# A change to a kernel

A Trainium2 kernel in raw Bass. Each change is traced through the code before it is run; then its result is given, and at the end why.

## The inputs

The reference program's inputs, by name, type and shape:

~~~text
x: float32 [3125, 128]
src: int32 [53125]
dst: int32 [53125]
edge_attr_128: float32 [53125, 128]
L0_gnn_W_fs: float32 [128, 64]
L0_gnn_b_fs: float32 [64]
L0_gnn_W_gn: float32 [128, 128]
L0_gnn_b_gn: float32 [128]
L0_gnn_W_gin: float32 [64, 128]
L0_gnn_b_gin: float32 [128]
L1_gnn_u: float32 [16, 128]
L1_gnn_W1: float32 [128, 512]
L1_gnn_b1: float32 [128]
L1_gnn_W2: float32 [128, 384]
L1_gnn_b2: float32 [128]
~~~

## The kernel

This version passes the check below. Parts that the changes do not touch are left out, as marked.

~~~python
import concourse.bass as bass
from concourse import mybir
from contextlib import ExitStack
N_NODES, N_EDGES, F, FE = 3125, 53125, 128, 64
P = 128
NT = -(-N_NODES // P)
NPAD = NT * P
TG = 4
GROUPS = [range(t, min(t + TG, NT)) for t in range(0, NT, TG)]
NG = len(GROUPS)
AHEAD = 2
LAG = 3
CH = 512
TPC = CH // P
RING = 4
RING2 = 8
NCH = -(-N_EDGES // (CH * RING2)) * RING2
EPAD = NCH * CH
HALF = EPAD // 2
NCH1 = NCH // 2
EC = EPAD // P
TPG = TPC - 1
NSPLIT = 3
SHARE = 2
PIECES = [range(NT * n // SHARE, NT * (n + 1) // SHARE) for n in range(SHARE)]
HOTS = RING2 // SHARE
NHOT = NCH // SHARE - 1
HC = EC // NCH1
ORDER = [0, 1, 4, 5, 2, 3, 6]
MID_GROUPS = [GROUPS[q] for q in ORDER]
PAIR = 2
XP = 4
XTRA = NCH1 // XP - 1
XJ = TPG - 1
XPARTS = [range(NT * n // XP, NT * (n + 1) // XP) for n in range(XP)]
EPS = 1e-5
DST_PAD = NPAD
WARM_UP = (36, 24)
MID = 2048
SKIP = 1 << 17
def gnn_program(nc, x, src1, src_hot1, src2, src_hot2, dst, edge_t, w_fs, b_fs, w_gn, b_gn, w_gin, b_gin, u, w1_t, b1,
                w2_t, b2, out):
    fp32, bf16, i32, u8 = mybir.dt.float32, mybir.dt.bfloat16, mybir.dt.int32, mybir.dt.uint8
    fp16 = mybir.dt.float16
    ALU = mybir.AluOpType
    ACT = mybir.ActivationFunctionType
    with ExitStack() as ctx:
        def sb(name, shape, dt=fp32):
            return ctx.enter_context(nc.sbuf_tensor(name, shape, dt))
        def sem(name):
            return ctx.enter_context(nc.semaphore(name))
        def sems(name, n):
            return [sem(f"{name}{i}") for i in range(n)]
        p_tab = nc.dram_tensor("p_tab", (NPAD, FE), fp32).ap()
        b_tab = nc.dram_tensor("b_tab", (NPAD, F), fp32).ap()
        same_dram = nc.dram_tensor("same_dram", (1, EPAD), u8).ap()
        max_rows = nc.dram_tensor("max_rows", (HALF + 1, 2 * FE), fp32).ap()
        seed_rows = nc.dram_tensor("seed_rows", (EPAD, F), fp32).ap()
        sum_rows = nc.dram_tensor("sum_rows", (EPAD + 1, F), fp32).ap()
        ident = sb("ident", [P, P])
        next_row = sb("next_row", [P, P])
        last_row = sb("last_row", [P, P])
        iota_f = sb("iota_f", [P, P])
        iota_i = sb("iota_i", [P, P], i32)
        iota_bf = sb("iota_bf", [P, NT, PAIR], bf16)
        node_i = sb("node_i", [P, NT], i32)
        node_f = sb("node_f", [P, NT])
        node_m = sb("node_m", [P, NT])
        ident_bf = sb("ident_bf", [P, P], bf16)
        ident_h = sb("ident_h", [P, P], fp16)
        zeros_bf = sb("zeros_bf", [P, P], bf16)
        eps = sb("eps", [P, 1])
        w0 = sb("w0", [P, FE + F])
        wgin = sb("wgin", [FE + 2, F])
        w1 = sb("w1", [P, 4, F])
        w2 = sb("w2", [P, 3, F])
        u0 = sb("u0", [P, 1])
        u0_wide = sb("u0_wide", [P, P])
        bias_p = sb("bias_p", [P, FE])
        bias_12 = sb("bias_12", [P, 2, F])
        bias_a = sb("bias_a", [P, F])
        bias_y = sb("bias_y", [P, F])
        xs = sb("xs", [P, NT, F])
        ht = sb("ht", [P, NT, F])
        stats = sb("stats", [P, NT, 6])
        mv = sb("mv", [P, NT, 2])
        std = sb("std", [P, NT])
        rstd = sb("rstd", [P, NT])
        shift = sb("shift", [P, NT])
        h = sb("h", [P, 2, TG, F])
        agg2_t = sb("agg2_t", [P, 2, 2, TG, P])
        res = agg2_t[:, 1, :, :, :]
        node_wide = agg2_t[:, :, :, :, :].rearrange("p a k t e -> p (a k t e)").bitcast(fp16)[:, 0:NT * P]
        node_wide = node_wide.rearrange("p (t e) -> p t e", t=NT)
        agg2_t = agg2_t[:, 0, :, :, :]
        p_out = sb("p_out", [P, NT, FE])
        agg1 = p_out
        carry = sb("carry", [P, FE])
        agg1_t = sb("agg1_t", [FE + 2, 2, TG, P])
        place = sb("place", [P, HALF], u8)
        same1 = place[:, :]
        ab = place[:, 0:4 * NT * 2 * F].bitcast(fp32).rearrange("p (t c) -> p t c", t=NT)
        agg2 = ab
        b_parts = place[:, 0:4 * NT * 2 * F].bitcast(bf16).rearrange("p (t c) -> p t c", t=NT)
        hot_src2 = p_out[:, :, :].rearrange("p t f -> p (t f)").bitcast(bf16).rearrange("p (t e) -> p t e", t=NT)
        dst_hi = sb("dst_hi", [P, EC], bf16)
        lo_bias = sb("lo_bias", [P, EC])
        same_row = sb("same_row", [P, EC], u8)
        same2 = sb("same2", [P, EPAD], u8)
        sizes = [2 * NT * NSPLIT * FE, 2 * 2 * NT * 2 * P, 4 * NT * FE, 2 * NT * P]
        ends = [sum(sizes[:n + 1]) for n in range(len(sizes))]
        parts, hot_src, rest, hot_x = (same2[:, e - n:e].bitcast(dt)
                                       for e, n, dt in zip(ends, sizes, (bf16, bf16, fp32, bf16)))
        hot_x = hot_x.rearrange("p (t e) -> p t e", t=NT)
        parts = parts.rearrange("p (t c) -> p t c", t=NT)
        hot_src = hot_src.rearrange("p (k t h e) -> p k t h e", k=2, t=NT, h=2)
        rest = rest.rearrange("p (t f) -> p t f", t=NT)
        src_i = sb("src_i", [P, NCH1, 2], i32)
        src_m = sb("src_m", [P, 2, 2], fp16)
        row_parts = sb("row_parts", [P, 2, NSPLIT, 2, FE], bf16)
        row_parts2 = row_parts[:, 0, :, :, :].rearrange("p s h f -> p s (h f)")
        src_x = sb("src_x", [P, XTRA], i32)
        src_mx = sb("src_mx", [P, 1], fp16)
        x_low = sb("x_low", [P, FE])
        src_i2 = sb("src_i2", [P, NHOT], i32)
        src_m2 = sb("src_m2", [P, 1], fp16)
        sign_lo = sb("sign_lo", [P, RING, HC, P], bf16)
        hot_hi = sb("hot_hi", [P, RING, HC // PAIR, NT, PAIR], bf16)
        upto = sb("upto", [P, NT])
        middle = sb("middle", [P, NT])
        seg_begin = sb("seg_begin", [P, NT])
        seg_end = sb("seg_end", [P, NT])
        seg_sign = sb("seg_sign", [P, NT])
        empty = sb("empty", [P, NT])
        sum_at_f = sb("sum_at_f", [P, NT])
        last_chunk = sb("last_chunk", [P, NG], i32)
        last_chunk_f = sb("last_chunk_f", [P, NG])
        in_upper = sb("in_upper", [P, 1 + NG])
        both_halves = sb("both_halves", [P, NG])
        step1_f = sb("step1_f", [P, NG])
        copies1 = sb("copies1", [P, NG], i32)
        copies2 = sb("copies2", [P, NG], i32)
        last_i = sb("last_i", [P, NT], i32)
        last_f = sb("last_f", [P, NT])
        upper = sb("upper", [P, NT])
        max_at_f = sb("max_at_f", [P, NT])
        seed_at_f = sb("seed_at_f", [P, NT])
        last_at = sb("last_at", [P, NT], i32)
        max_at = sb("max_at", [P, NT], i32)
        seed_at = sb("seed_at", [P, NT], i32)
        mid_i = sb("mid_i", [P, 1], i32)
        mid_f = sb("mid_f", [P, 1])
        is_mid = sb("is_mid", [P, NT])
        pick = sb("pick", [P, RING2, 2 * TPC], i32)
        rows = sb("rows", [P, RING2, TPC, F])
        edges = sb("edges", [P, RING, CH])
        dst_now, dst_before, dst_hi_i, dst_lo_i = (edges[:, k, 0:EC].bitcast(i32) for k in range(RING))
        seeds = sb("seeds", [P, RING, TPC, F])
        zeros = seeds[:, 0:2, :, :].rearrange("p k r f -> p (k r f)")
        fill = sb("fill", [P, 2, CH])
        msg = sb("msg", [P, 2, CH])
        scan = sb("scan", [P, 2, CH])
        back = sb("back", [P, RING, CH])
        ps = [ctx.enter_context(nc.psum_tensor(f"ps{i}", [P, 2 * CH], fp32)) for i in range(4)]
        bank = [ps[i // 2][:, (i % 2) * CH:(i % 2 + 1) * CH] for i in range(8)]
        hist = bank[4][:, 0:NT]
        seg_ps = bank[4][:, 2 * P:2 * P + 2 * NT]
        row_psx = bank[7][:, 0:NSPLIT * FE]
        src_psx = bank[6][:, P:P + P // 2].bitcast(fp16)
        bias_ps = bank[5][:, 0:2 * F]
        src_ps2 = bank[6][:, 0:P // 2].bitcast(fp16)
        row_ps2 = bank[7][:, 0:NSPLIT * F]
        row_ps = bank[5][:, 0:2 * NSPLIT * FE]
        src_ps = bank[6][:, 0:P].bitcast(fp16).rearrange("p (h e) -> p h e", h=2)
        x_loaded = sems("x_loaded", NG)
        w0_loaded = sem("w0_loaded")
        w12_loaded = sem("w12_loaded")
        dst_loaded = sem("dst_loaded")
        mid_loaded = sem("mid_loaded")
        s_pool = sem("s_pool")
        consts = sem("consts")
        dve_consts = sem("dve_consts")
        iota_ready = sem("iota_ready")
        bias_made = sem("bias_made")
        bias_ready = sem("bias_ready")
        u0_ready = sem("u0_ready")
        p_made = sem("p_made")
        g_made = sem("g_made")
        p_pre = sem("p_pre")
        p_relued = sem("p_relued")
        x0_added = sem("x0_added")
        a_made = sem("a_made")
        b_made = sem("b_made")
        a_ready = sem("a_ready")
        b_ready = sem("b_ready")
        split_dst = sem("split_dst")
        same_made = sem("same_made")
        same_stored = sem("same_stored")
        same1_loaded = sem("same1_loaded")
        same2_loaded = sem("same2_loaded")
        stats_done = sem("stats_done")
        var_done = sem("var_done")
        std_done = sem("std_done")
        rstd_done = sem("rstd_done")
        norm_ready = sem("norm_ready")
        h_ready = sem("h_ready")
        ht_made = sem("ht_made")
        ht_ready = sem("ht_ready")
        p_stored = sem("p_stored")
        act_warm = sem("act_warm")
        node_m_ready = sem("node_m_ready")
        node_wide_ready = sem("node_wide_ready")
        idents_ready = sem("idents_ready")
        src_loaded = sem("src_loaded")
        src2_loaded = sem("src2_loaded")
        hi_made = sem("hi_made")
        rest_made = sem("rest_made")
        mid_made = sem("mid_made")
        parts_ready = sem("parts_ready")
        staged = sem("staged")
        spread = sem("spread")
        hot_src_ready = sem("hot_src_ready")
        row_made = sem("row_made")
        staged_x = sem("staged_x")
        hotx_ready = sem("hotx_ready")
        partx_done = sem("partx_done")
        x_half = sem("x_half")
# ... lines 228 to 287 left out
        def gathers1(k, n):
            if k % XP != 1:
                return 2 * TPG * n
            return (2 * TPG - 1) * n + int(k == 1)
        def gathers2(k):
            return (TPC - 1, int(k == 0)) if k % SHARE == 0 else (TPC, 0)
        @block.sync
        def _(sp):
            x_v = x.rearrange("(t p) f -> p t f", p=P)
            def load_row(to, row, done):
                sp.dma_start(to, row.unsqueeze(0).to_broadcast([P, to.shape[-1]])).then_inc(done, 16)
# ... lines 299 to 309 left out
            sp.dma_start(src_i[:, :, :].rearrange("p g h -> p (g h)"), src_hot1).then_inc(src_loaded, 16)
            sp.dma_start(src_x[:, :], src1.rearrange("(m b) p c -> b c p m", b=XP)[1, 2 * XJ + 1, :, 1:],
                         allow_slow_non_contiguous=True).then_inc(src_loaded, 16)
            seed_blocks = seed_rows.rearrange("(g p r) f -> g p (r f)", p=P, r=2 * TPC)
            def feed1(i, k):
                g = RING * i + k
                if not (isinstance(i, int) and i == 0):
                    sp.wait_ge(got1[k], 16 * gathers1(k, i))
                sp.dma_start(pick[:, k, 0:2 * TPG], src1[bass.ds(g, 1), :, :].rearrange("o p c -> (o p) c")
                             ).then_inc(pick1_loaded[k], 16)
            def zero1(i, k):
                g = RING * i + k
                sp.dma_start(seed_blocks[bass.ds(g, 1), :, :].rearrange("o p c -> (o p) c"), zeros[:, :]
                             ).then_inc(zeroed, 16)
# ... lines 324 to 373 left out
            sp.wait_ge(row_made, NCH1)
            sp.wait_ge(partx_done, XP * XTRA)
            piece = EPAD // NG // P * P
            for q, g in enumerate(MID_GROUPS):
# ... lines 378 to 383 left out
            def pick2(i, k):
                c = RING2 * i + k
                if not isinstance(i, int):
                    each, more = gathers2(k)
                    sp.wait_ge(got2[k], 16 * (each * i + more))
                elif k < RING:
                    sp.wait_ge(got1[k], 16 * gathers1(k, NCH1 // RING))
                sp.dma_start(pick[:, k, 0:TPC], src2[bass.ds(c, 1), :, :].rearrange("o p c -> (o p) c")
                             ).then_inc(pick2_loaded[k], 16)
            def feed2(i, k):
                c, k4 = RING2 * i + k, k % RING
                if not isinstance(i, int):
                    pick2(i, k)
                if not isinstance(i, int) or k >= RING:
                    sp.wait_ge(summed, c - RING + 1)
                sp.dma_start(edges[:, k4, :], edge_t[bass.ds(c, 1), :, :].rearrange("o p c -> (o p) c")
# ... lines 400 to 426 left out
        def _(pool):
# ... lines 428 to 456 left out
            def gather1(i, k):
# ... lines 458 to 462 left out
                for j in range(TPG):
                    for half in range(2):
                        if (not isinstance(i, int) or RING * i + k > XP) and (k % XP, j, half) == (1, XJ, 1):
                            continue
                        nc.gpsimd.indirect_dma_start(
# ... lines 468 to 495 left out
            def gather2(i, k):
                c = RING2 * i + k
                pool.wait_ge(pick2_loaded[k], 16 * i + 16)
                if not isinstance(i, int):
                    pool.wait_ge(summed, c - RING2 + 1)
                pool.sem_inc(turn, 1)
                each, more = gathers2(k)
                for j in range(each + more if isinstance(i, int) else each):
                    nc.gpsimd.indirect_dma_start(
                        out=rows[:, k, j, :], out_offset=None, in_=b_tab[:, :],
                        in_offset=bass.IndirectOffsetOnAxis(ap=pick[:, k, j:j + 1], axis=0),
                    ).then_inc(got2[k], 16)
# ... lines 508 to 522 left out
            def norm_std(q, phase):
                n, g = phase * NG + q, (GROUPS, MID_GROUPS)[phase][q]
                act.wait_ge(var_done, n + 1)
                nc.scalar.activation(std[:, g.start:g.stop], mv[:, g.start:g.stop, 1], ACT.Sqrt,
                                     bias=eps[:, 0:1]).then_inc(std_done, 1)
            def relu_ht(q, phase):
                n, g = phase * NG + q, (GROUPS, MID_GROUPS)[phase][q]
                act.wait_ge(ht_made, n + 1)
                nc.scalar.activation(ht[:, g.start:g.stop, :].rearrange("p t f -> p (t f)"),
                                     bank[n % 2][:, 0:len(g) * P], ACT.Relu).then_inc(ht_ready, 1)
# ... lines 533 to 549 left out
            def store1(i, k):
                g = RING * i + k
                act.wait_ge(back1, g + 1)
                if not (isinstance(i, int) and i == 0):
                    act.wait_ge(stored1[k], 16 * i)
                nc.scalar.copy(back[:, k, :], bank[2 + k % 2]).then_inc(copied1, 1)
                act.wait_ge(copied1, g + 1)
                act.dma_start(max_chunks[bass.ds(g, 1), :, :].rearrange("o p c -> (o p) c"), back[:, k, :]
                              ).then_inc(stored1[k], 16)
            def split_row(i, k):
                g = RING * i + k
                act.wait_ge(row_made, g + 1)
                if not (isinstance(i, int) and g < 2):
                    act.wait_ge(rows_t, g - 1)
                nc.scalar.copy(row_parts[:, k % 2, :, :, :],
                               row_ps.rearrange("p (h s f) -> p s h f", h=2, s=NSPLIT)).then_inc(row_split, 1)
            def hist_signs(i, k):
                n = RING * i + k
                if not (isinstance(i, int) and i == 0):
                    act.wait_ge(hist_added, n - RING + 1)
                for j in range(HC):
                    last = nc.scalar.activation(sign_lo[:, k, j, :], iota_f[:, :], ACT.Sign,
                                                bias=lo_bias[:, bass.ds(HC * n + j, 1)])
                last.then_inc(sign_ready, 1)
# ... lines 574 to 594 left out
            def copy_agg1(q):
                m = len(MID_GROUPS[q])
                act.wait_ge(agg1_turned, q + 1)
                if q >= 2:
                    act.wait_ge(gin_done, q - 1)
                nc.scalar.copy(agg1_t[0:FE, q % 2, 0:m, :].rearrange("p t f -> p (t f)"), bank[2][0:FE, 0:m * P]
                               ).then_inc(agg1_t_ready, 1)
# ... lines 602 to 614 left out
            def relu2(i, k):
                c = RING2 * i + k
                act.wait_ge(pre_ready, c + 1)
                nc.scalar.activation(bank[2 + k % 2], msg[:, k % 2, :], ACT.Relu).then_inc(relued, 1)
            def store2(i, k):
                c, k4 = RING2 * i + k, k % RING
                act.wait_ge(back2, c + 1)
                if not (isinstance(i, int) and c < RING):
                    act.wait_ge(stored2[k4], 32 * i + 16 * (k // RING))
                nc.scalar.copy(back[:, k4, :], bank[4 + k % 2]).then_inc(copied2, 1)
                act.wait_ge(copied2, c + 1)
                act.dma_start(sum_chunks[bass.ds(c, 1), :, :].rearrange("o p c -> (o p) c"), back[:, k4, :]
                              ).then_inc(stored2[k4], 16)
            def split_row2(i, k):
                n = HOTS * i + k // SHARE
                act.wait_ge(piece_done, SHARE * (n + 1))
                if not (isinstance(n, int) and n == 0):
                    act.wait_ge(summed, SHARE * n + 1)
                nc.scalar.copy(row_parts2.rearrange("p s f -> p (s f)"), row_ps2).then_inc(row2_split, 1)
            def finish2(i, k, last=False):
                if k % SHARE == SHARE - 1 and not (last and k >= RING2 - SHARE):
                    split_row2(i, k)
                relu2(i, k)
                if not (isinstance(i, int) and i == 0 and k == 0):
                    store2(i if k else i - 1, (k - 1) % RING2)
# ... lines 640 to 642 left out
                nc.scalar.copy(b_parts[:, g.start:g.stop, 0:F], ab[:, g.start:g.stop, F:]).then_inc(b_hi_made, 1)
            for q, g in enumerate(GROUPS):
                act.wait_ge(b_rest_made, q + 1)
                nc.scalar.copy(b_parts[:, g.start:g.stop, F:2 * F], h[:, q % 2, 0:len(g), :]).then_inc(b_mid_made, 1)
            for k in range(RING2):
                finish2(0, k)
            with act.Fori(1, NCH // RING2 - 1) as i:
                for k in range(RING2):
                    finish2(i, k)
            for k in range(RING2):
                finish2(NCH // RING2 - 1, k, last=True)
            store2(NCH // RING2 - 1, RING2 - 1)
            for k in range(RING):
                act.wait_ge(stored2[k], 16 * (NCH // RING))
                act.sem_inc(copied2, 1)
            for q, g in enumerate(GROUPS):
                m = len(g)
                act.wait_ge(agg2_turned, q + 1)
                if q >= 2:
                    act.wait_ge(out_prod, q - 1)
                nc.scalar.copy(agg2_t[:, q % 2, 0:m, :].rearrange("p t f -> p (t f)"), bank[7][:, 0:m * P]
                               ).then_inc(agg2_t_ready, 1)
        @block.vector
        def _(dve):
            nc.vector.memset(fill[:, 1, CH - 1:CH], 0.0)
            nc.vector.memset(scan[:, 1, CH - 1:CH], 0.0)
            nc.vector.memset(agg1_t[FE:, :, :, :], 1.0)
            nc.vector.memset(in_upper[:, :], 0.0)
            nc.vector.memset(eps[:, :], EPS).then_inc(dve_consts, 1)
            dve.wait_ge(iota_ready, 1)
            nc.vector.tensor_scalar(node_m[:, :], node_i[:, :], MID, None, ALU.subtract).then_inc(node_m_ready, 1)
            def norm_stats(q, phase):
                n, g = phase * NG + q, (GROUPS, MID_GROUPS)[phase][q]
                for t in g:
                    last = nc.vector.bn_stats(stats[:, t, :], xs[:, t, :])
                last.then_inc(stats_done, 1)
                dve.wait_ge(stats_done, n + 1)
                for t in g:
                    last = nc.vector.bn_aggr(mv[:, t, :], stats[:, t, :])
                last.then_inc(var_done, 1)
            def norm_scale(q, phase):
                n, g = phase * NG + q, (GROUPS, MID_GROUPS)[phase][q]
                g0, g1 = g.start, g.stop
                dve.wait_ge(std_done, n + 1)
                nc.vector.reciprocal(rstd[:, g0:g1], std[:, g0:g1]).then_inc(rstd_done, 1)
                dve.wait_ge(rstd_done, n + 1)
                nc.vector.scalar_tensor_tensor(out=shift[:, g0:g1], in0=mv[:, g0:g1, 0], scalar=-1.0,
                                               in1=rstd[:, g0:g1], op0=ALU.mult, op1=ALU.mult
                                               ).then_inc(norm_ready, 1)
            def make_p(q):
                g = GROUPS[q]
                m = len(g)
                dve.wait_ge(p_made, q + 1)
                nc.vector.tensor_tensor(p_out[:, g.start:g.stop, :],
                                        bank[2 + q % LAG][:, 0:m * FE].rearrange("p (t f) -> p t f", f=FE),
                                        bias_p[:, :].unsqueeze(1).to_broadcast([P, m, FE]), ALU.add).then_inc(p_pre, 1)
                dve.wait_ge(p_pre, q + 1)
                nc.vector.tensor_scalar_max(p_out[:, g.start:g.stop, :], p_out[:, g.start:g.stop, :], 0.0
                                            ).then_inc(p_relued, 1)
            for q in range(AHEAD):
                dve.wait_ge(x_loaded[q], 16)
                norm_stats(q, 0)
                if q == 0:
                    norm_scale(0, 0)
            for q in range(NG):
                if q > 0:
                    norm_scale(q, 0)
                if q == 1:
                    dve.wait_ge(dst_loaded, 32)
                    nc.vector.tensor_tensor(same_row[:, :], dst_now[:, :], dst_before[:, :], ALU.is_equal
                                            ).then_inc(same_made, 1)
                if q + AHEAD < NG:
                    dve.wait_ge(x_loaded[q + AHEAD], 16)
                    norm_stats(q + AHEAD, 0)
                if q == LAG:
                    dve.wait_ge(w0_loaded, 16 * 3)
                if q >= LAG:
                    make_p(q - LAG)
            for q in range(NG - LAG, NG):
                make_p(q)
            dve.wait_ge(consts, 1)
            nc.vector.tensor_copy(ident_bf[:, :], ident[:, :])
            nc.vector.tensor_copy(ident_h[:, :], ident[:, :]).then_inc(idents_ready, 1)
            def stage(i, k):
                g = RING * i + k
                if not (isinstance(i, int) and g < 2):
                    dve.wait_ge(spread, g - 1)
                nc.vector.tensor_scalar(src_m[:, k % 2, :], src_i[:, bass.ds(g, 1), :].rearrange("p o h -> p (o h)"),
                                        MID, None, ALU.subtract).then_inc(staged, 1)
            def hots(i, k):
                g = RING * i + k
                dve.wait_ge(spread, g + 1)
                if not (isinstance(i, int) and g < 2):
                    dve.wait_ge(row_made, g - 1)
                nc.vector.tensor_tensor(hot_src[:, k % 2, :, :, :],
                                        src_ps.unsqueeze(1).to_broadcast([P, NT, 2, P]),
                                        node_wide[:, :, :].unsqueeze(2).to_broadcast([P, NT, 2, P]), ALU.is_equal
                                        ).then_inc(hot_src_ready, 1)
            def stage_x(n):
                if not (isinstance(n, int) and n == 0):
                    dve.wait_ge(spread, XP * (n - 1) + 2 if not (isinstance(n, int) and n == 1) else 1)
                nc.vector.tensor_scalar(src_mx[:, :], src_x[:, bass.ds(n, 1)], MID, None, ALU.subtract
                                        ).then_inc(staged_x, 1)
            def hots_x(n, b):
                g = XPARTS[b]
                dve.wait_ge(spread, XP * n + 2 if not (isinstance(n, int) and n == 0) else 1)
                if not (isinstance(n, int) and n == 0):
                    dve.wait_ge(partx_done, XP * (n - 1) + b + 1)
                nc.vector.tensor_tensor(hot_x[:, g.start:g.stop, :],
                                        src_psx.unsqueeze(1).to_broadcast([P, len(g), P]),
                                        node_wide[:, g.start:g.stop, :], ALU.is_equal).then_inc(hotx_ready, 1)
            def add_x(n, k):
                dve.wait_ge(partx_done, XP * (n + 1))
                nc.vector.tensor_copy(x_low[:, :], row_psx[:, 2 * FE:]).then_inc(x_half, 1)
                dve.wait_ge(x_half, 2 * n + 1)
                nc.vector.tensor_tensor(x_low[:, :], row_psx[:, FE:2 * FE], x_low[:, :], ALU.add).then_inc(x_half, 1)
                dve.wait_ge(x_half, 2 * n + 2)
                if not (isinstance(n, int) and XP * (n + 1) + 1 < RING):
                    dve.wait_ge(rows_t, XP * (n + 1) + 2 - RING)
                nc.vector.tensor_tensor(rows[:, (k + 1) % RING, XJ, FE:], row_psx[:, 0:FE], x_low[:, :], ALU.add
                                        ).then_inc(x_summed, 1)
            dve.wait_ge(src_loaded, 32)
            stage(0, 0)
            stage(0, 1)
            stage_x(0)
            dve.wait_ge(node_wide_ready, 1)
            hots(0, 0)
            dve.wait_ge(hi_made, 1)
            nc.vector.tensor_tensor(rest[:, :, :], p_out[:, :, :], parts[:, :, 0:FE], ALU.subtract).then_inc(rest_made, 1)
            for q, g in enumerate(GROUPS):
                dve.wait_ge(g_made, q + 1)
                dve.wait_ge(h_ready, q + 1)
                nc.vector.tensor_tensor(xs[:, g.start:g.stop, :], xs[:, g.start:g.stop, :],
                                        bank[q % 2][:, 0:len(g) * F].rearrange("p (t f) -> p t f", f=F), ALU.add
                                        ).then_inc(x0_added, 1)
                if q == NG // 2:
                    dve.wait_ge(mid_made, 1)
                    nc.vector.tensor_tensor(parts[:, :, 2 * FE:], rest[:, :, :], parts[:, :, FE:2 * FE], ALU.subtract
                                            ).then_inc(parts_ready, 1)
            nc.vector.tensor_scalar(dst_hi_i[:, :], dst_now[:, :], 7, None, ALU.arith_shift_right)
            nc.vector.tensor_scalar(dst_lo_i[:, :], dst_now[:, :], P - 1, None, ALU.bitwise_and).then_inc(split_dst, 1)
            dve.wait_ge(split_dst, 1)
            nc.vector.tensor_copy(dst_hi[:, :], dst_hi_i[:, :])
            nc.vector.tensor_scalar(lo_bias[:, :], dst_lo_i[:, :], -1.0, 0.5, ALU.mult, ALU.add)
            dve.wait_ge(iota_ready, 1)
            nc.vector.tensor_copy(iota_f[:, :], iota_i[:, :])
            nc.vector.tensor_copy(iota_bf[:, :, :], iota_i[:, 0:NT].unsqueeze(2).to_broadcast([P, NT, PAIR]))
            nc.vector.tensor_copy(node_f[:, :], node_i[:, :])
            dve.wait_ge(mid_loaded, 16)
            nc.vector.tensor_copy(mid_f[:, :], mid_i[:, :]).then_inc(split_dst, 1)
            dve.wait_ge(split_dst, 2)
            nc.vector.tensor_scalar(is_mid[:, :], node_f[:, :], mid_f[:, 0:1], None, ALU.is_equal)
            dve.wait_ge(w12_loaded, 16 * 8)
            nc.vector.tensor_copy(u0_wide[:, :], u0[:, 0:1].to_broadcast([P, P])).then_inc(u0_ready, 1)
            dve.wait_ge(bias_made, 1)
            nc.vector.tensor_tensor(bias_a[:, :], bias_ps[:, 0:F], bias_12[:, 0, :], ALU.add)
            nc.vector.tensor_tensor(bias_y[:, :], bias_ps[:, F:], bias_12[:, 1, :], ALU.add).then_inc(bias_ready, 1)
            def hist_hots(i, k):
                n, sets = RING * i + k, HC // PAIR
                if not (isinstance(i, int) and i == 0):
                    dve.wait_ge(hist_added, n - RING + 1)
                nc.vector.tensor_tensor(hot_hi[:, k, :, :, :],
                                        dst_hi[:, bass.ds(HC * n, HC)].rearrange("p (s o c) -> p s o c", s=sets, o=1)
                                        .to_broadcast([P, sets, NT, PAIR]),
                                        iota_bf[:, :, :].unsqueeze(1).to_broadcast([P, sets, NT, PAIR]),
                                        ALU.is_equal).then_inc(hot_ready, 1)
            def scan1(i, k):
                g = RING * i + k
                peeled = isinstance(i, int) and i == 0
                if not peeled or k > 0:
                    dve.wait_ge(scanned1, g)
                if not peeled or k >= 2:
                    dve.wait_ge(back1, g - 1)
                dve.wait_ge(rows_t, g + 1)
                nc.vector.tensor_tensor_scan(scan[:, k % 2, :], same1[:, bass.ds(CH * g, CH)], bank[k % 2],
                                             scan[:, (k + 1) % 2, CH - 1:CH], ALU.mult, ALU.max
                                             ).then_inc(scanned1, 1)
            for k in range(RING):
                hist_hots(0, k)
            hots_x(0, 0)
            hots(0, 1)
            stage(0, 2)
            dve.wait_ge(same1_loaded, 32)
            def work1(i, k, ahead=True):
                g, per = RING * i + k, RING // XP
                looped = not isinstance(i, int)
                if ahead:
                    hist_hots(i + 1, k)
                scan1(i, k)
                if k % XP == 0 and (looped or 0 < g <= XP * XTRA):
                    add_x(per * i + k // XP - 1, k)
                if ahead or k + 2 < RING:
                    hots(i + (k + 2) // RING, (k + 2) % RING)
                if looped or g + 1 < XP * XTRA:
                    hots_x(per * i + (k + 1) // XP, (k + 1) % XP)
                if k % XP == XP // 2 and (looped or g // XP + 1 < XTRA):
                    stage_x(per * i + k // XP + 1)
                if ahead or k + 3 < RING:
                    stage(i + (k + 3) // RING, (k + 3) % RING)
            for k in range(RING):
                work1(0, k)
            with dve.Fori(1, NCH1 // RING - 2) as i:
                for k in range(RING):
                    work1(i, k)
            for k in range(RING):
                work1(NCH1 // RING - 2, k)
            step = [0]
            def link(ins):
                step[0] += 1
                ins.then_inc(seg_step, 1)
                dve.wait_ge(seg_step, step[0])
            def take_counts():
                dve.wait_ge(hist_done, 1)
                link(nc.vector.tensor_copy(seg_sign[:, :], hist))
            def place_segments():
                whole = NG - 1
                dve.wait_ge(seg_moved, 1)
                link(nc.vector.tensor_tensor_scan(upto[:, :], zeros_bf[:, 0:NT], seg_ps[:, NT:], 0.0, ALU.add, ALU.add))
                link(nc.vector.scalar_tensor_tensor(out=middle[:, :], in0=seg_ps[:, NT:], scalar=-0.5, in1=upto[:, :],
                                                    op0=ALU.mult, op1=ALU.add))
                nc.vector.scalar_tensor_tensor(out=seg_begin[:, :], in0=seg_ps[:, 0:NT], scalar=0.5, in1=middle[:, :],
                                               op0=ALU.mult, op1=ALU.add)
                link(nc.vector.scalar_tensor_tensor(out=seg_end[:, :], in0=seg_sign[:, :], scalar=0.5, in1=middle[:, :],
                                                    op0=ALU.mult, op1=ALU.add))
                nc.vector.tensor_tensor(empty[:, :], seg_begin[:, :], seg_end[:, :], ALU.is_equal)
                link(nc.vector.tensor_scalar(last_f[:, :], seg_end[:, :], -1.0, 0.0, ALU.add, ALU.max))
                nc.vector.tensor_copy(last_i[:, :], last_f[:, :])
                link(nc.vector.tensor_scalar(upper[:, :], last_f[:, :], float(HALF), float(1 - EPAD), ALU.is_ge, ALU.mult))
                nc.vector.tensor_scalar(last_chunk[:, 0:whole], last_i[:, TG - 1:NT - 1:TG], CH.bit_length() - 1, None,
                                        ALU.arith_shift_right)
                nc.vector.tensor_scalar(last_chunk[:, whole:], last_i[:, NT - 1:], CH.bit_length() - 1, None,
                                        ALU.arith_shift_right)
                link(nc.vector.scalar_tensor_tensor(out=max_at_f[:, :], in0=last_f[:, :], scalar=2.0, in1=upper[:, :],
                                                    op0=ALU.mult, op1=ALU.add))
                nc.vector.tensor_copy(last_chunk_f[:, :], last_chunk[:, :])
                link(nc.vector.scalar_tensor_tensor(out=max_at_f[:, :], in0=empty[:, :], scalar=float(2 * HALF),
                                                    in1=max_at_f[:, :], op0=ALU.mult, op1=ALU.max))
                nc.vector.tensor_scalar(in_upper[:, 1:], last_chunk_f[:, :], float(NCH1), None, ALU.is_ge)
                nc.vector.scalar_tensor_tensor(out=sum_at_f[:, :], in0=empty[:, :], scalar=float(EPAD),
                                               in1=last_f[:, :], op0=ALU.mult, op1=ALU.max)
                link(nc.vector.scalar_tensor_tensor(out=seed_at_f[:, :], in0=empty[:, :], scalar=float(SKIP),
                                                    in1=seg_begin[:, :], op0=ALU.mult, op1=ALU.add))
                nc.vector.tensor_tensor(both_halves[:, :], in_upper[:, 1:], in_upper[:, 0:NG], ALU.subtract)
                link(nc.vector.scalar_tensor_tensor(out=step1_f[:, :], in0=in_upper[:, 1:], scalar=float(-NCH1),
                                                    in1=last_chunk_f[:, :], op0=ALU.mult, op1=ALU.add))
                link(nc.vector.scalar_tensor_tensor(out=step1_f[:, :], in0=both_halves[:, :], scalar=float(NCH1 - 1),
                                                    in1=step1_f[:, :], op0=ALU.mult, op1=ALU.max))
                nc.vector.tensor_copy(max_at[:, :], max_at_f[:, :])
                nc.vector.tensor_copy(last_at[:, :], sum_at_f[:, :])
                nc.vector.tensor_copy(seed_at[:, :], seed_at_f[:, :])
                nc.vector.tensor_scalar(copies2[:, :], last_chunk_f[:, :], float(RING + 1), None, ALU.add)
                nc.vector.tensor_scalar(copies1[:, :], step1_f[:, :], float(RING + 1), None, ALU.add
                                        ).then_inc(rows_known, 1)
            for k in range(RING):
                work1(NCH1 // RING - 1, k, ahead=False)
                if k == 0:
                    take_counts()
                if k == 1:
                    place_segments()
            dve.wait_ge(carry_loaded, 16)
            def clean_agg1(q):
                g = MID_GROUPS[q]
                dve.wait_ge(agg_got[ORDER[q]], 16 * len(g))
                for t in g:
                    last = nc.vector.scalar_tensor_tensor(out=agg1[:, t, :], in0=carry[:, :], scalar=is_mid[:, t:t + 1],
                                                          in1=agg1[:, t, :], op0=ALU.mult, op1=ALU.max)
                last.then_inc(agg1_ready, 1)
            def add_gin(q):
                g0, g1 = MID_GROUPS[q].start, MID_GROUPS[q].stop
                dve.wait_ge(gin_done, q + 1)
                nc.vector.tensor_tensor(xs[:, g0:g1, :], xs[:, g0:g1, :],
                                        bank[3][:, 0:(g1 - g0) * F].rearrange("p (t f) -> p t f", f=F), ALU.add
                                        ).then_inc(x1_ready, 1)
                dve.wait_ge(x1_ready, q + 1)
            def norm(q):
                n = NG + q
                norm_scale(q, 1)
                dve.wait_ge(norm_ready, n + 1)
                dve.wait_ge(ht_made, n - 1)
                for j, t in enumerate(MID_GROUPS[q]):
                    last = nc.vector.tensor_scalar(h[:, n % 2, j, :], xs[:, t, :], rstd[:, t:t + 1], shift[:, t:t + 1],
                                                   ALU.mult, ALU.add)
                last.then_inc(h_ready, 1)
            dve.wait_ge(x0_added, NG)
            clean_agg1(0)
            for q in range(AHEAD):
                clean_agg1(q + 1)
                add_gin(q)
                norm_stats(q, 1)
                norm(q)
            for q in range(NG):
                g0, g1 = MID_GROUPS[q].start, MID_GROUPS[q].stop
                if q + AHEAD < NG:
                    add_gin(q + AHEAD)
                    norm_stats(q + AHEAD, 1)
                if q + AHEAD + 1 < NG:
                    clean_agg1(q + AHEAD + 1)
                dve.wait_ge(a_made, q + 1)
                nc.vector.tensor_tensor(ab[:, g0:g1, 0:F], bank[5][:, 0:(g1 - g0) * F].rearrange("p (t f) -> p t f", f=F),
                                        bias_a[:, :].unsqueeze(1).to_broadcast([P, g1 - g0, F]), ALU.add
                                        ).then_inc(a_ready, 1)
                if q + AHEAD < NG:
                    norm(q + AHEAD)
            def fill2(i, k):
                c = RING2 * i + k
                peeled = isinstance(i, int) and i == 0
                dve.wait_ge(seeds_t, c + 1)
                if not peeled or k > 0:
                    dve.wait_ge(filled2, c)
                nc.vector.tensor_tensor_scan(fill[:, k % 2, :], same2[:, bass.ds(CH * c, CH)], bank[k % 2],
                                             fill[:, (k + 1) % 2, CH - 1:CH], ALU.mult, ALU.add
                                             ).then_inc(filled2, 1)
            def join2(i, k):
                c = RING2 * i + k
                peeled = isinstance(i, int) and i == 0
                dve.wait_ge(summed, c + 1)
                dve.wait_ge(filled2, c + 1)
                if not peeled or k >= 2:
                    dve.wait_ge(scanned2, c - 1)
                nc.vector.tensor_tensor(msg[:, k % 2, :], fill[:, k % 2, :], bank[2 + k % 2], ALU.add
                                        ).then_inc(pre_ready, 1)
            def scan2(i, k):
                c = RING2 * i + k
                peeled = isinstance(i, int) and i == 0
                dve.wait_ge(relued, c + 1)
                if not peeled or k > 0:
                    dve.wait_ge(scanned2, c)
                if not peeled or k >= 2:
                    dve.wait_ge(back2, c - 1)
                nc.vector.tensor_tensor_scan(scan[:, k % 2, :], same2[:, bass.ds(CH * c, CH)], bank[2 + k % 2],
                                             scan[:, (k + 1) % 2, CH - 1:CH], ALU.mult, ALU.add
                                             ).then_inc(scanned2, 1)
            def stage2(n):
                if not (isinstance(n, int) and n == 0):
                    dve.wait_ge(spread2, n)
                nc.vector.tensor_scalar(src_m2[:, :], src_i2[:, bass.ds(n, 1)], MID, None, ALU.subtract
                                        ).then_inc(staged2, 1)
            def hots2(i, k):
                c, g = RING2 * i + k, PIECES[k % SHARE]
                dve.wait_ge(spread2, HOTS * i + k // SHARE + 1)
                if not (isinstance(i, int) and c < SHARE):
                    dve.wait_ge(piece_done, c - SHARE + 1)
                nc.vector.tensor_tensor(hot_src2[:, g.start:g.stop, :],
                                        src_ps2.unsqueeze(1).to_broadcast([P, len(g), P]),
                                        node_wide[:, g.start:g.stop, :], ALU.is_equal).then_inc(hot2_ready, 1)
            def work2(i, k, last=False):
                fill2(i, k)
                if not (isinstance(i, int) and i == 0 and k == 0):
                    scan2(i if k else i - 1, (k - 1) % RING2)
                join2(i, k)
                if not (last and k + 1 >= RING2 - SHARE):
                    hots2(i + (k + 1) // RING2, (k + 1) % RING2)
                if k % SHARE == 0 and not (last and k >= RING2 - 2 * SHARE):
                    stage2(HOTS * i + k // SHARE + 1)
            dve.wait_ge(src2_loaded, 16)
            stage2(0)
            for q in range(NG + 1):
                if q < NG:
                    g0, g1 = GROUPS[q].start, GROUPS[q].stop
                    dve.wait_ge(b_hi_made, q + 1)
                    if q >= 2:
                        dve.wait_ge(b_parts_ready, q - 1)
                    nc.vector.tensor_tensor(h[:, q % 2, 0:g1 - g0, :], ab[:, g0:g1, F:], b_parts[:, g0:g1, 0:F],
                                            ALU.subtract).then_inc(b_rest_made, 1)
                if q == 0:
                    dve.wait_ge(b_stored, 16 * NG)
                if q > 0:
                    g0, g1 = GROUPS[q - 1].start, GROUPS[q - 1].stop
                    dve.wait_ge(b_mid_made, q)
                    dve.wait_ge(b_rest_made, min(q + 1, NG))
                    nc.vector.tensor_tensor(b_parts[:, g0:g1, 2 * F:3 * F], h[:, (q - 1) % 2, 0:g1 - g0, :],
                                            b_parts[:, g0:g1, F:2 * F], ALU.subtract).then_inc(b_parts_ready, 1)
            hots2(0, 0)
            dve.wait_ge(same2_loaded, 16 * NG)
            for k in range(RING2):
                work2(0, k)
            with dve.Fori(1, NCH // RING2 - 1) as i:
                for k in range(RING2):
                    work2(i, k)
            for k in range(RING2):
                work2(NCH // RING2 - 1, k, last=True)
            scan2(NCH // RING2 - 1, RING2 - 1)
            for q in range(NG):
                g0, g1 = GROUPS[q].start, GROUPS[q].stop
                m = g1 - g0
                dve.wait_ge(out_prod, q + 1)
                nc.vector.tensor_tensor(res[:, q % 2, 0:m, :],
                                        bank[q][:, 0:m * F].rearrange("p (t f) -> p t f", f=F),
                                        bias_y[:, :].unsqueeze(1).to_broadcast([P, m, F]), ALU.add).then_inc(out_pre, 1)
                dve.wait_ge(out_pre, q + 1)
                nc.vector.scalar_tensor_tensor(out=xs[:, g0:g1, :].rearrange("p t f -> p (t f)"),
# ... lines 1034 to 1037 left out
        def _(pe):
            def turn_h(q, phase):
                n = phase * NG + q
                pe.wait_ge(h_ready, n + 1)
                if n >= 2:
                    pe.wait_ge(ht_ready, n - 1)
                for j in range(len((GROUPS, MID_GROUPS)[phase][q])):
                    last = nc.tensor.transpose(bank[n % 2][:, j * P:(j + 1) * P], h[:, n % 2, j, :], ident[:, :])
                last.then_inc(ht_made, 1)
            def times(to, g, weights, made, stop=True):
                w = weights.shape[-1]
                for j, t in enumerate(g):
                    last = nc.tensor.matmul(to[:, j * w:(j + 1) * w], ht[:, t, :], weights, start=True, stop=stop)
                last.then_inc(made, 1)
            def warm_up(n):
                for _ in range(n):
                    nc.tensor.matmul(bank[7][:, 0:P], zeros_bf[:, :], zeros_bf[:, :], start=True, stop=True)
# ... lines 1055 to 1066 left out
            def spread_src(i, k, x=None):
# ... lines 1068 to 1073 left out
                elif g > 0:
                    pe.wait_ge(hotx_ready, min(max(g - 1, 1), XP * XTRA))
                for half in range(2):
                    last = nc.tensor.transpose(src_ps[:, half, :],
# ... lines 1078 to 1082 left out
            def part_x(n, b):
                pe.wait_ge(hotx_ready, XP * n + b + 1)
                if b == 0 and not (isinstance(n, int) and n == 0):
                    pe.wait_ge(x_summed, n)
                for t in XPARTS[b]:
                    last = nc.tensor.matmul(row_psx, hot_x[:, t, :], parts[:, t, :], start=(t == 0), stop=(t == NT - 1))
                last.then_inc(partx_done, 1)
# ... lines 1090 to 1099 left out
            def make_rows(i, k):
                g = RING * i + k
                pe.wait_ge(hot_src_ready, g + 1)
                if not (isinstance(i, int) and g < 1):
                    pe.wait_ge(row_split, g)
                for half in range(2):
                    for t in range(NT):
                        last = nc.tensor.matmul(row_ps[:, half * NSPLIT * FE:(half + 1) * NSPLIT * FE],
                                                hot_src[:, k % 2, t, half, :], parts[:, t, :],
                                                start=(t == 0), stop=(t == NT - 1))
                last.then_inc(row_made, 1)
            def hist_set(i, k):
                pe.wait_ge(hot_ready, RING * i + k + 1)
                pe.wait_ge(sign_ready, RING * i + k + 1)
                for j in range(HC):
                    last = nc.tensor.matmul(hist, sign_lo[:, k, j, :], hot_hi[:, k, j // PAIR, :, j % PAIR],
                                            start=False, stop=False)
                last.then_inc(hist_added, 1)
            def seg_products():
                pe.wait_ge(seg_step, 1)
                pe.wait_ge(s_pool, 5)
                nc.tensor.matmul(seg_ps[:, 0:NT], next_row[:, :], seg_sign[:, :], start=True, stop=True)
                nc.tensor.matmul(seg_ps[:, NT:], last_row[:, :], seg_sign[:, :], start=True, stop=True
                                 ).then_inc(seg_moved, 1)
            def turn1(i, k, ahead=True):
                g, per = RING * i + k, RING // XP
                looped = not isinstance(i, int)
                peeled = isinstance(i, int) and i == 0
                pe.wait_ge(got1[k], 16 * gathers1(k, i + 1))
                if k % XP == 1 and (looped or g > XP):
                    pe.wait_ge(x_summed, per * i + k // XP)
                if not peeled or k >= 2:
                    pe.wait_ge(scanned1, g - 1)
                for j in range(TPG):
# ... lines 1134 to 1138 left out
                last.then_inc(rows_t, 1)
                if ahead or k + 2 < RING:
                    spread_src(i + (k + 2) // RING, (k + 2) % RING,
                               x=per * i + (k + 1) // XP if k % XP == XP - 1 and (looped or (g + 1) // XP < XTRA) else None)
                if ahead:
                    hist_set(i + 1, k)
                elif k == 1:
                    seg_products()
                if ahead or k + 1 < RING:
                    make_rows(i + (k + 1) // RING, (k + 1) % RING)
                if looped or g < XP * XTRA:
                    part_x(per * i + k // XP, k % XP)
                pe.wait_ge(scanned1, g + 1)
                if not peeled or k >= 2:
                    pe.wait_ge(copied1, g - 1)
                for j in range(TPC):
# ... lines 1155 to 1176 left out
            def turn_agg1(q):
                pe.wait_ge(agg1_ready, q + 1)
                if q > 0:
                    pe.wait_ge(agg1_t_ready, q)
                for j, t in enumerate(MID_GROUPS[q]):
                    last = nc.tensor.transpose(bank[2][0:FE, j * P:(j + 1) * P], agg1[:, t, :], ident[:, :])
                last.then_inc(agg1_turned, 1)
            def gin(q):
                pe.wait_ge(agg1_t_ready, q + 1)
                if q > 0:
                    pe.wait_ge(x1_ready, q)
                for j in range(len(MID_GROUPS[q])):
                    last = nc.tensor.matmul(bank[3][:, j * F:(j + 1) * F], agg1_t[:, q % 2, j, :], wgin[:, :],
                                            start=True, stop=True)
                last.then_inc(gin_done, 1)
# ... lines 1192 to 1209 left out
            def front2(i, k):
# ... lines 1211 to 1213 left out
                pe.wait_ge(seeds_loaded[k4], 32 * i + 16 * (k // RING) + 16)
                if not peeled or k >= 2:
                    pe.wait_ge(filled2, c - 1)
                for j in range(TPC):
                    last = nc.tensor.transpose(bank[k % 2][:, j::TPC], seeds[:, k4, j, :], ident[:, :])
                last.then_inc(seeds_t, 1)
                pe.wait_ge(edges_loaded[k4], 32 * i + 16 * (k // RING) + 16)
                if not peeled or k >= 2:
                    pe.wait_ge(scanned2, c - 1)
                nc.tensor.matmul(bank[2 + k % 2], w1[:, 2, :], edges[:, k4, :], start=True, stop=False)
# ... lines 1224 to 1234 left out
            def back_2(i, k):
                c = RING2 * i + k
                peeled = isinstance(i, int) and i == 0
                pe.wait_ge(scanned2, c + 1)
                if not peeled or k >= 2:
                    pe.wait_ge(copied2, c - 1)
                for j in range(TPC):
                    last = nc.tensor.transpose(bank[4 + k % 2][:, j * P:(j + 1) * P], scan[:, k % 2, j::TPC],
                                               ident[:, :])
                last.then_inc(back2, 1)
            def spread2_src(n):
                pe.wait_ge(staged2, n + 1)
                if not (isinstance(n, int) and n == 0):
                    pe.wait_ge(hot2_ready, SHARE * n)
                nc.tensor.transpose(src_ps2, src_m2[:, 0:1].to_broadcast([P, P]), ident_h[:, :]).then_inc(spread2, 1)
            def piece2(i, k):
                c = RING2 * i + k
                pe.wait_ge(hot2_ready, c + 1)
                if k % SHARE == 0 and not (isinstance(i, int) and c == 0):
                    pe.wait_ge(row2_split, HOTS * i + k // SHARE)
                for t in PIECES[k % SHARE]:
                    last = nc.tensor.matmul(row_ps2, hot_src2[:, t, :], b_parts[:, t, 0:NSPLIT * F],
                                            start=(t == 0), stop=(t == NT - 1))
                last.then_inc(piece_done, 1)
            def work2(i, k, last=False):
                front2(i, k)
                if k % SHARE == SHARE - 1 and not (last and k >= RING2 - 2 * SHARE):
                    spread2_src(HOTS * i + k // SHARE + 1)
                if not (last and k >= RING2 - SHARE):
                    piece2(i, k)
                if not (isinstance(i, int) and i == 0 and k == 0):
                    back_2(i if k else i - 1, (k - 1) % RING2)
# ... lines 1267 to 1282 left out
            def turn_agg2(q):
                pe.wait_ge(agg_got[q], 32 * len(GROUPS[q]))
                if q > 0:
                    pe.wait_ge(agg2_t_ready, q)
                for j, t in enumerate(GROUPS[q]):
                    last = nc.tensor.transpose(bank[7][:, j * P:(j + 1) * P], agg2[:, t, 0:F], ident[:, :])
                last.then_inc(agg2_turned, 1)
# ... lines 1290 to 1296 left out
def kernel(x, src, dst, edge_attr_128, L0_gnn_W_fs, L0_gnn_b_fs, L0_gnn_W_gn, L0_gnn_b_gn, L0_gnn_W_gin,
# ... lines 1298 to 1318 left out
    ins = [nc.dram_tensor(name, a.shape, mybir.dt.from_np(a.dtype), kind="ExternalInput").ap()
           for name, a in arrays.items()]
    out = nc.dram_tensor("out", (N_NODES, F), mybir.dt.float32, kind="ExternalOutput").ap()
# ... lines 1322 to 1325 left out
~~~

## The check

Each version is built for the chip and then run in the instruction-level simulator with its race detector on. The run must end, and the outputs must be finite and agree with the reference within bounds. A version can fail by a data race, a semaphore race, a deadlock, NaN or inf, wrong values, a read of memory that it has not written, or a refusal by the build. The simulator fills memory that was never written with NaN and refuses most reads of bytes that still belong to an earlier tile. The race detector takes semaphore waits and drains, with what follows from them, as order. Queue order serves between TensorE's matmuls and transposes, except in the row-tile case below; on another engine it does not order a compute instruction's write after an earlier compute instruction's read, whatever the distance. It also counts as data races, when nothing orders them, two engines on one PSUM bank and 32-partition quadrant, reads included; two matmuls from different row tiles of one tiling mode into one bank and quadrant; and two Pool instructions in which different Q7 cores both read or both write the same 16 partitions, the cores being counted from each operand's start partition. A wait on an engine's compute instruction covers its earlier compute instructions. Most reads of SBUF or PSUM bytes last written under another tensor's name are refused, padding included.

## Change 1, to the kernel above

~~~diff
--- before.py
+++ after.py
@@ -29,7 +29,7 @@
 ORDER = [0, 1, 4, 5, 2, 3, 6]
 MID_GROUPS = [GROUPS[q] for q in ORDER]
 PAIR = 2
-XP = 4
+XP = 2
 XTRA = NCH1 // XP - 1
 XJ = TPG - 1
 XPARTS = [range(NT * n // XP, NT * (n + 1) // XP) for n in range(XP)]
@@ -835,7 +835,7 @@
                     hots(i + (k + 2) // RING, (k + 2) % RING)
                 if looped or g + 1 < XP * XTRA:
                     hots_x(per * i + (k + 1) // XP, (k + 1) % XP)
-                if k % XP == XP // 2 and (looped or g // XP + 1 < XTRA):
+                if k % XP == XP // RING and (looped or g // XP + 1 < XTRA):
                     stage_x(per * i + k // XP + 1)
                 if ahead or k + 3 < RING:
                     stage(i + (k + 3) // RING, (k + 3) % RING)
~~~

### Trace

1. Hunk by hunk. Hunk 1 sets `XP = 2`, altering `XTRA`, `XPARTS`, the shape of `src_x`, the load of `src_x`, `gathers1`, the skipped gather, `per`, and every wait on `spread`, `hotx_ready`, `partx_done`, `x_summed`, `staged_x`. It touches `hot_x`, `src_psx` (bank 6), `row_psx` (bank 7) and `rows`. Hunk 2 moves `stage_x` from `k % XP == XP // 2` to `XP // RING`, which is now 0, so even k.

2. Constants: `NCH` = 104, `NCH1` = 52, `NT` = 25, `XTRA` = 25, `per` = 2. `XPARTS` is 0..11 and 12..24, which covers every tile. `src_x` takes chunks 2m+1 for m = 1..25: 25 columns, chunks 3, 5, ..., 51. Shapes agree.

3. Space. `src_x` grows from 48 to 100 bytes. Large buffers: `same2` 53248, `place` 26624, `xs` and `ht` 25600, `p_out` 6400, `h` 4096, `agg2_t` 8192, `rows` 16384, `edges` and `seeds` 16384, `fill`/`msg`/`scan` 12288, `back` 8192, giving 177408. The printed constants, weights, histograms and medium buffers bring 208836, the small vectors 2732: 211568. Usable is about 212992. Rounding each tensor to 32 bytes would add about 944, giving 212512. It fits.

4. Does the skipped gather match the counts? `RING * i + k > XP` and `k % XP == 1`: chunk 1 gathers six, chunk 3 five, chunk 5 five. `gathers1(1, n)` = 5n+1 and `gathers1(3, n)` = 5n. Slot 3 reaches 80 after the first trip and PE waits 80; slot 1 reaches 96 and PE waits 96. The last trip, n = 13, gives 66 and 65 gathers. Exact.

5. Who fills the skipped bytes? `add_x` at even g has n = g/2-1 and writes `rows[:, (k + 1) % RING, XJ, FE:]`, chunk g+1. At g = 2, n = 0 fills chunk 3; at g = 50, n = 24 fills chunk 51 (`g <= XP * XTRA`). `turn1` for g = 3 waits `x_summed` 1; for g = 51 it waits 25. Slot reuse: chunk c waits `rows_t` c-3, the turn of c-4. For n = 0, 3 < RING skips the wait, and slot 3 has had no reader.

6. Does the moved `stage_x` close a cycle? At even g it stages n = g/2+1, waiting `spread` 2n (1 for n = 1). That count comes from `spread_src(2n-1)`, issued in turn 2n-3, before. The consumer is `spread_src(2n+1, x=n)` in turn 2n-1, while `stage_x(n)` sits in `work1` 2n-2. In `work1` 2n-1 `hots_x(n, 0)` waits `spread` 2n+2, already fed. With k odd, the staging would stand after that very wait; the second hunk removes this. Last: g = 46 stages 24, and turn 47 passes x = 24. The loop covers g = 4..43 and stages up to 22. No gap.

7. Can `src_psx` be overwritten early, or bank 6 collide? `hots_x` index m = 2n+b runs in `work1` m-1. From g = 3 on, `spread_src(g)` in its printed branch waits `hotx_ready` g-1, so index g-2, which follows `hots(g-1)` in the same trip. For g = 3, x = 1 it waits 2: both reads of x = 0 are over. For g = 51 it waits 50, index 49, made in `work1` 48. The loop branch and the `staged_x` wait are left out and are not guessed at. The later DVE read, `hots(g)`, waits `spread` g+1.

8. `hot_x` reuse: index m waits `partx_done` m-1, the product of m-2 on the same part. In `work1` g that is `part_x` g-1, issued in turn g-1; that product waits `hotx_ready` g, from `work1` g-2. This gap is tighter than with four parts, but acyclic. Index 24 waits 23, index 49 waits 48.

9. Bank 7: `add_x` n waits `partx_done` 2n+2, both halves. `part_x(n, 0)` waits `x_summed` n, delivered in `work1` 2n after `scan1`, whose `rows_t` 2n+1 PE has already raised. So neither a bank conflict nor a deadlock. Start flag at t = 0 and stop at 24 remain a single accumulation group. In the first trips, part 1 is issued in turn 1, then `add_x(0)` in `work1` 2.

10. `x_low` rewritten after the previous add read it: `partx_done` 2n+2 follows `part_x(n, 0)`, which waited for `x_summed` n. The chain orders the write. `x_half` rises by two per call, matching 2n+1 and 2n+2. The final `partx_done` wait is 50, equal to the products made.

11. Weighing: no fault found. The riskiest access is the write of `src_mx` in the moved `stage_x`; it is closed by `dve.wait_ge(spread, XP * (n - 1) + 2 ...)` against the previous transpose. What remains is the unseen part of `spread_src`. The forecast is a pass.

Verdict before the run: it passes the check (chance of passing: 88 in 100).

### Result

The version passed the check. It also gave the right result on a Trainium2 chip.

## Why change 1 passed

A near version deadlocked:

~~~text
DeadlockException: Deadlock detected!
simulate(): machine quiescent with 7 timeline(s) still parked — deadlock:
  Core 0: PE waits for DVE, DVE waits for PE.
  The program has branches, so an instruction said to be still to come may never run.
  Core 0: PE is stuck at I-3920 (Matmult, kernel.py:1081): staged_x (Sem155) is 1 and must be >= 2. DVE I-2414 (TensorScalarPtr, kernel.py:744) would add 1, but comes 4 instructions after I-2408, where DVE is stuck; 5 more instructions would add to it.
[cut]
~~~

From that version to this one:

~~~diff
--- before.py
+++ after.py
@@ -836,5 +836,5 @@
                 if looped or g + 1 < XP * XTRA:
                     hots_x(per * i + (k + 1) // XP, (k + 1) % XP)
-                if k % XP == XP // 2 and (looped or g // XP + 1 < XTRA):
+                if k % XP == XP // RING and (looped or g // XP + 1 < XTRA):
                     stage_x(per * i + k // XP + 1)
                 if ahead or k + 3 < RING:
~~~

The easy break is the order of staging and use. PE's `turn1` for g = 1 calls `spread_src` for chunk 3 with x = 1, and the message shows that a PE instruction there needs `staged_x` >= 2. The increment comes from `stage_x(1)`. In `work1`, `hots` and `hots_x` stand before `stage_x`. At g = 1, `hots(0, 3)` and `hots_x(1, 0)` both wait `spread` >= 4, which needs `spread_src` of chunk 3.

With XP = 2, the near version's `k % XP == XP // 2` is true at odd k, so `stage_x(1)` comes after those waits. DVE needs PE's fourth `spread` and PE needs DVE's second `staged_x`: the printed cycle, with `staged_x` at 1. I-2414 is likely `stage_x(1)`, and I-2408 likely one of the two `spread` waits; the message does not name its semaphore.

Here `k % XP == XP // RING` means k % 2 == 0. `stage_x(1)` runs in `work1` 0 and needs only `spread` >= 1. In general column n is staged in `work1` 2n-2 behind `spread` >= 2n, raised in turn 2n-3, and used in turn 2n-1. The rule is from code and message: an increment must not follow, on its own queue, a wait that depends on it.

The trace in hindsight. The forecast was right. Step 6 decided it: it gives `spread` 2n for the staging, 2n+2 for the later `hots_x(n, 0)`, and says that odd k would place the staging behind that wait. `hots`, just before it, has the same threshold 2n+2, so the near version may already stop there; the conclusion is unchanged. Step 1 overstates its list: the `spread` waits in `stage` (g-1) and `hots` (g+1) do not contain `XP` and do not change. The recount gives 211568 bytes, gathers of 66 and 65, index 49 in `work1` 48 and 50 products. Step 6 leaned on the unprinted `staged_x` wait in `spread_src`; the near message confirms a wait for 2. The pass settles, for the simulator, step 3's space question and the reuse doubts of steps 7 to 10. The chip result shows the right values in the run made there.

To carry over. When a constant that sets the period of a software pipeline changes, recompute every `k %` condition. For each staging step, check that it comes before the first wait on its own queue that needs the other engine's use of what it stages.
